# A change to a kernel

A Trainium2 kernel in raw Bass for eight cores. Each change is traced through the code before it is run; then its result is given, and at the end why.

## The inputs

From the reference program:

~~~python
kernel_name = 'mk_vit_tower_cls_d1_tok_img512_d41d87'
~~~

The reference program's inputs, by name, type and shape, before any split over the cores:

~~~text
x: float32 [16, 32, 32, 29]
cls_tok: float32 [1, 1, 512]
L0_tok_W: float32 [29, 512]
L0_attn_log_lambda: float32 [128]
L0_attn_B: float32 [128, 512]
L0_attn_C: float32 [512, 128]
L0_attn_log_dt: float32 []
L0_ffn_Wa: float32 [3, 160, 160]
L0_ffn_ba: float32 [3, 160]
L0_ffn_Ws: float32 [3, 160, 160]
L0_ffn_bs: float32 [3, 160]
~~~

## The kernel

This version passes the check below. Parts that the changes do not touch are left out, as marked.

~~~python
import math
from contextlib import ExitStack
import numpy as np
import concourse.bass as bass
from concourse import mybir
F32 = mybir.dt.float32
F32R = mybir.dt.float32r
BF16 = mybir.dt.bfloat16
I32 = mybir.dt.int32
ALU = mybir.AluOpType
ACT = mybir.ActivationFunctionType
AX = mybir.AxisListType
P = 128
CORES = 8
GROUP = 512
SLOTS = 80
SLOT_BASE = 1024.0
BLK = 32
NB = P // BLK
EPS = 1e-5
HALF = 0.5
OPC_ADD, ALU_LO, OP_START, NIB_A = 25, 16, 10, 0
IN_OP = OP_START + OPC_ADD
X_OP = 80 + OPC_ADD
FIELDS, NIB = 4, 16
RESULT = 100
OUT_LO, RES_END = 128, 192
DELTA = 2 * NIB + 1
NFEAT = 9
PIPE_ROWS = 2 * NFEAT
KF = 64
MAGIC = 1.5 * 2.0 ** 23
C_IDENT, C_NTRI, C_SLOT, C_NIBW, C_HOT, C_VAR, C_ROW, C_END = np.cumsum(
    [0, P, P, SLOTS, FIELDS * NIB, NIB, 8, 1]).tolist()
F_MAIN, F_MAIN_REM, F_REM_MAIN, F_REM, F_W3, F_B3, F_END = np.cumsum([0, 2 * P, 2 * BLK, 2 * P, P, 3 * BLK, 1]).tolist()
def position_table(seq_len, d_model):
    position = np.arange(seq_len, dtype=np.float32)[:, None]
    div_term = np.exp(np.arange(0, d_model, 2, dtype=np.float32) * (-math.log(10000.0) / d_model))
    pe = np.zeros((seq_len, d_model), dtype=np.float32)
    pe[:, 0::2] = np.sin(position * div_term)
    pe[:, 1::2] = np.cos(position * div_term)
    return pe
def constants(pe, batch):
    k = np.zeros((P, C_END), np.float32)
    i = np.arange(P)
    k[:, C_IDENT:C_NTRI] = np.eye(P)
    k[:, C_NTRI:C_SLOT] = -(i[:, None] >= i[None, :]).astype(np.float32)
    k[:, C_SLOT:C_NIBW] = SLOT_BASE + np.arange(SLOTS)
    k[:, C_NIBW:C_HOT] = np.tile(NIB - np.arange(NIB), FIELDS)
    k[:, C_HOT:C_VAR] = np.arange(NIB)
    wide = pe.astype(np.float64)
    k[:, C_VAR:C_ROW] = wide.var(axis=1).reshape(8, P).T
    k[:, C_ROW] = i < batch
    return k
def after(eng, sem, count):
    if count > 0:
        eng.wait_ge(sem, count)
def vit_layer(nc, x_rep, x_nat, bw, lam, consts, peT_in, pe, wc, cls, ffn, wf, out):
    BATCH, D = out.shape[0], out.shape[2]
    TOK = out.shape[1] - 1
    NS = P
    F = x_nat.shape[1]
    GT = GROUP
    TPG = GT // P
    TILES = TOK // P
    G = BATCH * TOK // GT
    HALVES = TILES // TPG
    DC = D // P
    RG = NS + BLK
    WARM, WARM_MORE = 7, 3
    assert D == 512 and F <= BLK - 1 and TILES == 2 * TPG
    def tiles(g):
        return TPG + 1 if g == 1 else TPG
    def tile0(g):
        return TPG * ((g - 1) // BATCH)
    def h_index(g, c):
        return c if g == 1 else 1 + TPG * (g - 1) + c
    more = []
    for g in range(1, G + 1):
        for j in range(1, -(-tiles(g) * P // SLOTS)):
            more.append((G + 1 + len(more), g, j))
    PASSES = G + len(more)
    STORES = G + 3
    ctx = ExitStack()
    with ctx:
        def sb(name, shape, dt=F32):
            return ctx.enter_context(nc.sbuf_tensor(name, shape, dt))
        def sem(name):
            return ctx.enter_context(nc.semaphore(name))
        BW = sb("BW", [P, DC, RG])
# ... lines 91 to 132 left out
        w_feat = sb("w_feat", [KF, 8, P], F32R)
        xr = sb("xr", [P, G, GT])
        xT = sb("xT", [P, G, GT], F32R)
        x_in = sb("x_in", [P, G, TPG, F])
        q_prod = sb("q_prod", [P, TPG, F])
# ... lines 138 to 141 left out
        ALL = 1 + TPG * G
# ... lines 143 to 151 left out
        marks, both = sb("marks", [P, TPG + 1, 3]), sb("both", [P, TPG + 1, 2])
# ... lines 153 to 172 left out
        bank = [ctx.enter_context(nc.psum_tensor(f"bank{n}", [P, 512], F32)) for n in range(8)]
# ... lines 174 to 191 left out
        w_hi, w_split, wf_hi, wf_split, rows_zeroed, bf_ready = (
            sem(n) for n in ("w_hi", "w_split", "wf_hi", "wf_split", "rows_zeroed", "bf_ready"))
        first_hi, first_split, x_hi, x_split, u_ready, w_doubled = (
            sem(n) for n in ("first_hi", "first_split", "x_hi", "x_split", "u_ready", "w_doubled"))
        var_summed, var_shifted, ve1_ready, sd1_ready = (sem(n) for n in ("var_summed", "var_shifted", "ve1_ready", "sd1_ready"))
        root1 = [sem(f"root1_{n}") for n in range(4)]
        state_scaled, state_turned, stateT_ready = (sem(n) for n in ("state_scaled", "state_turned", "stateT_ready"))
        h_ready, h_added, h_centre, h_squared, ve2_ready, sd2_ready, scale_done, o_scaled = (
            sem(n) for n in ("h_ready", "h_added", "h_centre", "h_squared", "ve2_ready", "sd2_ready", "scale_done", "o_scaled"))
        root2 = [sem(f"root2_{n}") for n in range(4)]
        thr_step, thr_ready, marks_done, row_masked, both_done, masks_done, active_done, sum_done = (
            sem(n) for n in ("thr_step", "thr_ready", "marks_done", "row_masked", "both_done", "masks_done", "active_done", "sum_done"))
        hits_done, max_done, nib_done, op_step, op_done, op_hi, op_split, feat_done, rows_ready = (
            sem(n) for n in ("hits_done", "max_done", "nib_done", "op_step", "op_done", "op_hi", "op_split", "feat_done", "rows_ready"))
        slots_ready, slot_done, over_step, over_ready = (
            sem(n) for n in ("slots_ready", "slot_done", "over_step", "over_ready"))
        sel_ready, gather_ready, selT_ready, gather_copied, selT_copied = (
            sem(n) for n in ("sel_ready", "gather_ready", "selT_ready", "gather_copied", "selT_copied"))
        l1_ready, l1_rem_ready, relu1, relu1_rem, l2_ready, relu2 = (
            sem(n) for n in ("l1_ready", "l1_rem_ready", "relu1", "relu1_rem", "l2_ready", "relu2"))
        y3_parts, y3_biased, y3_ready = (sem(n) for n in ("y3_parts", "y3_biased", "y3_ready"))
        y3_masked, res_done, res_rounded, res_back, delta_ready, spread_ready, o_done = (
            sem(n) for n in ("y3_masked", "res_done", "res_rounded", "res_back", "delta_ready", "spread_ready", "o_done"))
        o_stored, o_restored = sem("o_stored"), sem("o_restored")
        block = ctx.enter_context(nc.Block())
        def u_tile(c):
            return bank[0][:, c * RG:(c + 1) * RG] if c < TPG - 1 else bank[1][:, 0:RG]
        def ps_pe(k):
            return bank[(3 if k < TPG else 5) + k % 2][:, 0:RG]
        def own(g):
            return slice(h_index(g, 0), h_index(g, 0) + tiles(g))
        def rows_of(g):
            first = 1 + P * tile0(g)
            return out[(g - 1) % BATCH, first:first + GT, :].rearrange("(c p) d -> p c d", p=P)
        @block.sync
        def _(sp):
            def load_x(part, groups):
                a, b = groups
                sp.dma_start(xr[:, a:b, :], x_rep[:, a * GT:b * GT].rearrange("p (g n) -> p g n", n=GT)
                             ).then_inc(ld_xr[part], 16)
                sp.dma_start(x_in[:, a:b, :, :],
                             x_nat[a * GT:b * GT, :].rearrange("(g c p) f -> p g c f", p=P, c=TPG)).then_inc(ld_xn[part], 16)
            def load_peT(n):
                sp.dma_start(peT[:, 2 * n:2 * n + 2, :, :], peT_in[:, 2 * n:2 * n + 2, :, :]).then_inc(ld_peT[n], 16)
            def load_pe(n):
                sp.dma_start(pe_sb[:, 2 * n:2 * n + 2, :],
                             pe[2 * P * n:2 * P * (n + 1), :].rearrange("(c p) d -> p c d", p=P)).then_inc(ld_pe[n], 16)
            sp.dma_start(lam_sb[:, :], lam).then_inc(ld_lam, 16)
            sp.dma_start(BW[:, :, :], bw).then_inc(ld_bw, 16)
            load_peT(0)
            sp.dma_start(xr[:, 0, :], x_rep[:, 0:GT]).then_inc(ld_xr[0], 16)
            load_peT(1)
            sp.dma_start(k_sb[:, :], consts).then_inc(ld_k, 16)
            sp.dma_start(x_in[:, 0, :, :], x_nat[0:GT, :].rearrange("(c p) f -> p c f", p=P)).then_inc(ld_xn[0], 16)
            sp.dma_start(cls_sb[:, :], cls).then_inc(ld_cls, 16)
            sp.dma_start(wc_sb[:, :], wc).then_inc(ld_wc, 16)
            load_pe(0)
            load_x(1, (1, 2))
            load_peT(2)
            load_pe(1)
            sp.dma_start(wf_sb[:, :, :], wf).then_inc(ld_wf, 16)
            load_peT(3)
            sp.dma_start(ffn_sb[:, :], ffn).then_inc(ld_ffn, 16)
            load_pe(2)
            load_pe(3)
            load_x(2, (2, G))
            for g in range(1, G):
                sp.wait_ge(o_done, g)
                sp.dma_start(rows_of(g), o_sb[:, h_index(g, 0):h_index(g, TPG), :]).then_inc(o_stored, 16)
                if g == 1:
                    sp.dma_start(out[:, 0, :], o_sb[0:BATCH, TPG, :]).then_inc(o_stored, 16)
            sp.wait_ge(o_scaled, G)
            mine = slice(h_index(G, 0), h_index(G, TPG))
            for cols in (slice(0, OUT_LO), slice(RES_END, D)):
                sp.dma_start(rows_of(G)[:, :, cols], o_sb[:, mine, cols]).then_inc(o_stored, 16)
            sp.wait_ge(o_done, G)
            sp.dma_start(rows_of(G)[:, :, OUT_LO:RES_END], o_sb[:, mine, OUT_LO:RES_END]).then_inc(o_stored, 16)
            sp.wait_ge(o_stored, 16 * STORES)
            sp.wait_ge(over_ready, 1)
            again = sp.value_load(over_flag[0:1, 0:1], min_val=0, max_val=1)
            with sp.If(again > 0):
                sp.wait_ge(o_done, PASSES)
                for g in range(1, G + 1):
                    sp.dma_start(rows_of(g)[:, :, OUT_LO:RES_END],
                                 o_sb[:, h_index(g, 0):h_index(g, TPG), OUT_LO:RES_END]).then_inc(o_restored, 16)
                sp.dma_start(out[:, 0, :], o_sb[0:BATCH, TPG, :]).then_inc(o_restored, 16)
                sp.wait_ge(o_restored, 16 * (G + 1))
            sp.nop()
        @block.gpsimd
        def _(pool):
            g_ = nc.gpsimd
            g_.iota(t_row[:, :], pattern=[[1, TOK]], base=0, channel_multiplier=0,
                    allow_small_or_imprecise_dtypes=True).then_inc(t_ready, 1)
            g_.memset(ones_bf[:, :], 1.0)
            pool.wait_ge(ld_bw, 16)
            g_.tensor_copy(BW2[:, :, 0:NS], BW[:, :, 0:NS])
            g_.tensor_scalar(BW2[:, :, NS:RG], BW[:, :, NS:RG], 2.0, None, ALU.mult).then_inc(w_doubled, 1)
            g_.memset(feat_rows[:, :, :].bitcast(F32), 0.0).then_inc(rows_zeroed, 1)
            pool.wait_ge(rows_zeroed, 1)
            def split_x(g):
                pool.wait_ge(ld_xr[min(g - 1, 2)], 16)
                g_.tensor_scalar(xT[:, g - 1, :], xr[:, g - 1, :], 1.0, None, ALU.mult).then_inc(x_hi, 1)
                pool.wait_ge(x_hi, g - 1)
                g_.tensor_tensor(xT[64:P, g - 1, :], xr[64:P, g - 1, :], xT[64:P, g - 1, :].bitcast(F32), ALU.subtract
                                 ).then_inc(x_split, 1)
                pool.wait_ge(x_split, g - 1)
            split_x(2)
            pool.wait_ge(ld_k, 16)
            g_.tensor_copy(ntri_bf[:, :], k_sb[:, C_NTRI:C_SLOT]).then_inc(bf_ready, 1)
            pool.wait_ge(bf_ready, 1)
            pool.wait_ge(wf_hi, 1)
            r = slice(BLK, KF)
            g_.tensor_tensor(w_feat[r, :, :], wf_sb[r, :, :], w_feat[r, :, :].bitcast(F32), ALU.subtract).then_inc(wf_split, 1)
            pool.wait_ge(wf_split, 1)
            for g in range(1, G + 1):
                if g + 2 <= G:
                    split_x(g + 2)
                nt, T, mine = tiles(g), slice(0, tiles(g)), own(g)
                pool.wait_ge(root2[3], g)
                g_.tensor_scalar(out_scale[:, mine], rs2[:, 3, T], 1.0, None, ALU.add)
                g_.tensor_tensor(out_bias[:, mine], h_neg[:, mine], rs2[:, 3, T], ALU.mult).then_inc(scale_done, 1)
                g_.tensor_tensor(op_c[:, T, :], h1[:, mine, X_OP:X_OP + 2], h_neg[:, mine].unsqueeze(2).to_broadcast([P, nt, 2]), ALU.add
                                 ).then_inc(op_step, 1)
                pool.wait_ge(op_step, g)
                g_.tensor_tensor(op_y[:, T, :], op_c[:, T, :], rs2[:, 3, T].unsqueeze(2).to_broadcast([P, nt, 2]), ALU.mult
                                 ).then_inc(op_done, 1)
                pool.wait_ge(op_done, g)
                after(pool, rows_ready, g - 1)
                g_.tensor_copy(feat[:, T, 4:8:2], op_y[:, T, :]).then_inc(op_hi, 1)
                pool.wait_ge(op_hi, g)
                g_.tensor_tensor(feat[:, T, 5:8:2], op_y[:, T, :], feat[:, T, 4:8:2].bitcast(F32), ALU.subtract).then_inc(op_split, 1)
                if g < G:
                    pool.wait_ge(slot_done, g)
                    after(pool, gather_ready, g - 2)
                    after(pool, selT_ready, g - 2)
                    for c in range(nt):
                        ins = g_.tensor_scalar(sel[:, g % 2, c, :], slot_no, slot_of[:, h_index(g, c):h_index(g, c) + 1], None, ALU.is_equal)
                    ins.then_inc(sel_ready, 1)
        @block.scalar
        def _(act):
            a = nc.scalar
            act.wait_ge(ld_lam, 16)
            a.activation(lam_sb[:, 0:2 + NS], lam_sb[:, 0:2 + NS], ACT.Exp).then_inc(lam_exp, 1)
            for n in range(HALVES):
                mine = slice(TPG * n, TPG * (n + 1))
                act.wait_ge(clip_done, 2 * n + 1)
                a.activation(weight[:, mine, :], weight[:, mine, :], ACT.Exp).then_inc(decay_exp, 1)
                act.wait_ge(clip_done, 2 * n + 2)
                a.activation(ratio[:, GT * n:GT * (n + 1)], ratio[:, GT * n:GT * (n + 1)], ACT.Exp, scale=-1.0).then_inc(decay_exp, 1)
                if n == 0:
                    act.wait_ge(ld_xr[0], 16)
                    a.copy(xT[:, 0, :], xr[:, 0, :]).then_inc(first_hi, 1)
            def copy_pe(k):
                act.wait_ge(pe_proj, k + 1)
                a.copy(pe_u[:, k, :], ps_pe(k)).then_inc(pe_copied, 1)
            def sqrt1(g):
                act.wait_ge(ve1_ready, g)
                a.activation(sd1[:, :], ve1[:, :], ACT.Sqrt).then_inc(sd1_ready, 1)
            def sqrt2(g):
                act.wait_ge(ve2_ready, g)
                a.activation(sd2[:, 0:tiles(g)], ve2[:, 0:tiles(g)], ACT.Sqrt).then_inc(sd2_ready, 1)
            def square(g, c):
                i = h_index(g, c)
                act.wait_ge(h_added, i + 1)
                a.activation(o_sb[:, i, :], h1[:, i, :], ACT.Square, bias=h_sum[:, i:i + 1], scale=-float(D), accum_out=h_sq[:, i:i + 1]
                             ).then_inc(h_squared, 1)
            def scale_out(g, which):
                act.wait_ge(scale_done, g)
                for c in which:
                    i = h_index(g, c)
                    ins = a.activation(o_sb[:, i, :], h1[:, i, :], ACT.Identity, bias=out_bias[:, i:i + 1], scale=out_scale[:, i:i + 1])
                if c == tiles(g) - 1:
                    ins.then_inc(o_scaled, 1)
            def copy_gather(n, g):
                act.wait_ge(gather_ready, n)
                a.copy(featT[:, :], ps_c[0:KF, P:P + SLOTS])
                if tiles(g) > TPG:
                    after(act, spread_ready, n - 1)
                    a.copy(selT[:, TPG, :], ps_c[0:SLOTS, 3 * P:4 * P])
                after(act, y3_masked, n - 1)
                a.copy(slot_mask[:, :], ps_c[0:SLOTS, 2 * P:2 * P + 2]).then_inc(gather_copied, 1)
            def hidden1(n):
                act.wait_ge(l1_ready, n)
                a.activation(hid1[:, 0:4, :], ps_hid, ACT.Relu).then_inc(relu1, 1)
                act.wait_ge(l1_rem_ready, n)
                a.activation(hid1[:, 4, :], ps_c[:, 0:SLOTS], ACT.Relu).then_inc(relu1_rem, 1)
            def copy_selT(n):
                act.wait_ge(selT_ready, n)
                after(act, spread_ready, n - 1)
                a.copy(selT[:, 0:TPG, :], ps_sel[0:SLOTS, :].rearrange("p (c t) -> p c t", t=P)).then_inc(selT_copied, 1)
            def hidden2(n):
                act.wait_ge(l2_ready, n)
                after(act, y3_parts, n - 1)
                a.activation(hid2[:, :, :], ps_hid[:, 0:3, :], ACT.Relu).then_inc(relu2, 1)
            def bias_y3(n):
                act.wait_ge(ld_ffn, 16)
                act.wait_ge(y3_parts, n)
                after(act, y3_ready, n - 1)
                a.activation(y3[:, :], ps_c[0:3 * BLK, 0:SLOTS], ACT.Identity, bias=b3).then_inc(y3_biased, 1)
            copy_pe(0)
            copy_pe(1)
            act.wait_ge(ones_ready, 1)
            a.activation(root_of_one[:, :], mean_ones[:, 0:1], ACT.Sqrt)
            copy_pe(2)
            act.wait_ge(cls_step, 3)
            a.activation(cls_sd[:, :], cls_ve[:, :], ACT.Sqrt).then_inc(cls_root, 1)
            copy_pe(3)
            sqrt1(1)
            for k in range(TPG, TPG + 2):
                copy_pe(k)
            act.wait_ge(ld_wf, 16)
            a.copy(w_feat[:, :, :], wf_sb[:, :, :]).then_inc(wf_hi, 1)
            for s in range(G + 1):
                g, e = s + 1, s + 2
                if s == 0:
                    square(g, 0)
                    sqrt1(e)
                    square(g, 1)
                    square(g, 2)
                    square(g, 3)
                    square(g, TPG)
                    sqrt2(g)
                    copy_pe(TPG + 2)
                    copy_pe(TPG + 3)
                    scale_out(g, range(tiles(g)))
                elif s < G - 1:
                    square(g, 0)
                    sqrt1(e)
                    square(g, 1)
                    copy_gather(s, s)
                    square(g, 2)
                    hidden1(s)
                    square(g, 3)
                    sqrt2(g)
                    copy_selT(s)
                    hidden2(s)
                    bias_y3(s)
                    scale_out(g, range(tiles(g)))
                elif s == G - 1:
                    square(g, 0)
                    square(g, 1)
                    copy_gather(s, s)
                    square(g, 2)
                    hidden1(s)
                    square(g, 3)
                    sqrt2(g)
                    hidden2(s)
                    bias_y3(s)
                    copy_selT(s)
                    scale_out(g, range(tiles(g)))
                else:
                    copy_gather(s, s)
                    hidden1(s)
                    copy_selT(s)
                    hidden2(s)
                    bias_y3(s)
            act.wait_ge(over_ready, 1)
            again = act.value_load(over_flag[0:1, 0:1], min_val=0, max_val=1)
            with act.If(again > 0):
                for n, g, j in more:
                    copy_gather(n, g)
                    hidden1(n)
                    copy_selT(n)
                    hidden2(n)
                    bias_y3(n)
            act.nop()
        @block.vector
        def _(dve):
            v = nc.vector
            v.memset(mean_ones[:, :], 1.0 / D).then_inc(ones_ready, 1)
            v.memset(ones5[:, :], 1.0)
            v.memset(feat[:, :, NFEAT - 1:NFEAT].bitcast(F32), 1.0)
            dve.wait_ge(lam_exp, 1)
            v.tensor_scalar(log_decay[:, :], lam_sb[:, 0:2 + NS], lam_sb[:, 1:2], -1.0, ALU.mult, ALU.mult).then_inc(ld_step, 1)
            v.tensor_scalar(rate[:, :], lam_sb[:, 0:1], lam_sb[:, 1:2], 0.0, ALU.mult, ALU.max).then_inc(ld_step, 1)
            dve.wait_ge(ld_step, 2)
            v.tensor_scalar(log_decay[:, :], log_decay[:, :], 0.0, None, ALU.min).then_inc(ld_step, 1)
            def clip(n):
                for c in range(TPG * n, TPG * (n + 1)):
                    ins = v.tensor_scalar(weight[:, c, :], log_decay[:, 2:2 + NS], t_col[:, c:c + 1], -30.0, ALU.mult, ALU.max)
                ins.then_inc(clip_done, 1)
            def clip_turned(n):
                cols = slice(GT * n, GT * (n + 1))
                v.tensor_scalar(ratio[:, cols], t_row[:, cols], log_decay[:, 0:1], 30.0, ALU.mult, ALU.add).then_inc(room_left, 1)
                dve.wait_ge(room_left, n + 1)
                v.tensor_scalar(ratio[:, cols], ratio[:, cols], rate[:, 0:1], 0.0, ALU.min, ALU.max).then_inc(clip_done, 1)
            dve.wait_ge(ld_step, 3)
            clip(0)
            dve.wait_ge(w_mean_ready, 1)
            v.reduce_sum(w_mean[:, :], bank[6][:, 0:DC * BLK].rearrange("p (c f) -> p f c", c=DC), axis=AX.X).then_inc(w_mean_sum, 1)
            dve.wait_ge(w_mean_sum, 1)
            v.tensor_tensor(W4T[:, :, :, :], BW[:, :, NS:RG].unsqueeze(2).to_broadcast([P, DC, NB, BLK]),
                            w_mean[:, :].unsqueeze(1).unsqueeze(1).to_broadcast([P, DC, NB, BLK]), ALU.subtract
                            ).then_inc(w_centred, 1)
            dve.wait_ge(t_ready, 1)
            clip_turned(0)
            clip(1)
            clip_turned(1)
            dve.wait_ge(first_hi, 1)
            v.tensor_tensor(xT[64:P, 0, :], xr[64:P, 0, :], xT[64:P, 0, :].bitcast(F32), ALU.subtract).then_inc(first_split, 1)
            dve.wait_ge(decay_exp, 1)
            v.tensor_scalar(weight[:, 0:TPG, :], weight[:, 0:TPG, :], 1e6, 1.0, ALU.mult, ALU.min).then_inc(weight_ready, 1)
            dve.wait_ge(r_ready, 1)
            v.tensor_copy(r_x[:, :], bank[5][:, 0:RG]).then_inc(r_part, 1)
            dve.wait_ge(r_part, 1)
            for r in (slice(BLK, 2 * BLK), slice(3 * BLK, P)):
                v.tensor_tensor(r_x[r, :], bank[5][r, 0:RG], r_x[r, :].bitcast(F32), ALU.subtract).then_inc(r_split, 1)
            dve.wait_ge(decay_exp, 3)
            v.tensor_scalar(weight[:, TPG:TILES, :], weight[:, TPG:TILES, :], 1e6, 1.0, ALU.mult, ALU.min).then_inc(weight_ready, 1)
            def cls_mean():
                dve.wait_ge(ld_cls, 16)
                v.bn_stats(cls_st[:, :], cls_sb[:, 0:D]).then_inc(cls_step, 1)
                dve.wait_ge(cls_step, 1)
                v.bn_aggr(cls_mv[:, :], cls_st[:, :]).then_inc(cls_step, 1)
                dve.wait_ge(cls_step, 2)
                v.tensor_scalar(clsT[:, :], cls_sb[:, D:D + DC], cls_mv[:, 0:1], None, ALU.subtract).then_inc(clsT_ready, 1)
                v.tensor_scalar(cls_ve[:, :], cls_mv[:, 1:2], EPS, None, ALU.add).then_inc(cls_step, 1)
            def cls_norm(k):
                if k == 0:
                    dve.wait_ge(cls_root, 1)
                    v.reciprocal(cls_r[:, 0:1], cls_sd[:, :]).then_inc(cls_step, 1)
                elif k == 1:
                    dve.wait_ge(cls_step, 4)
                    v.tensor_tensor(cls_r[:, 1:2], cls_r[:, 0:1], cls_r[:, 0:1], ALU.mult).then_inc(cls_step, 1)
                elif k == 2:
                    dve.wait_ge(cls_step, 5)
                    v.scalar_tensor_tensor(cls_r[:, 2:3], cls_r[:, 1:2], -0.5, cls_ve[:, :], ALU.mult, ALU.mult).then_inc(cls_step, 1)
                else:
                    dve.wait_ge(cls_step, 6)
                    v.scalar_tensor_tensor(cls_r[:, 3:4], cls_r[:, 2:3], 1.5, cls_r[:, 0:1], ALU.add, ALU.mult).then_inc(cls_step, 1)
            def cls_carry():
                dve.wait_ge(cls_step, 7)
                dve.wait_ge(cls_state, 1)
                v.tensor_tensor(carry_cls[:, :], bank[7][:, 0:1], cls_r[:, 3:4], ALU.mult).then_inc(cls_step, 1)
                dve.wait_ge(cls_step, 8)
                v.tensor_copy(stateT_cls[:, :], carry_cls[:, 0:1].to_broadcast([P, P])).then_inc(cls_ready, 1)
            def u_var(g):
                dve.wait_ge(u_ready, g)
                dve.wait_ge(ld_xn[min(g - 1, 2)], 16)
                for c in range(TPG):
                    ins = v.scalar_tensor_tensor(q_prod[:, c, :], u_tile(c)[:, NS:NS + F], 1.0 / D, x_in[:, g - 1, c, :],
                                                 ALU.mult, ALU.mult, accum_out=q_sum[:, c:c + 1])
                ins.then_inc(var_summed, 1)
            def u_var_pe(g):
                t0 = tile0(g)
                dve.wait_ge(var_summed, g)
                v.tensor_tensor(ve1[:, :], q_sum[:, :], var_pe[:, t0:t0 + TPG], ALU.add).then_inc(var_shifted, 1)
            def u_var_eps(g):
                dve.wait_ge(var_shifted, g)
                v.tensor_scalar(ve1[:, :], ve1[:, :], 0.0, EPS, ALU.max, ALU.add).then_inc(ve1_ready, 1)
            def newton(k, sems, n, t, sd, ve, nt):
                if k:
                    dve.wait_ge(sems[k - 1], n)
                if k == 0:
                    ins = v.reciprocal(t[:, 0, 0:nt], sd)
                elif k == 1:
                    ins = v.tensor_tensor(t[:, 1, 0:nt], t[:, 0, 0:nt], t[:, 0, 0:nt], ALU.mult)
                elif k == 2:
                    ins = v.scalar_tensor_tensor(t[:, 2, 0:nt], t[:, 1, 0:nt], -0.5, ve, ALU.mult, ALU.mult)
                else:
                    ins = v.scalar_tensor_tensor(t[:, 3, 0:nt], t[:, 2, 0:nt], 1.5, t[:, 0, 0:nt], ALU.add, ALU.mult)
                ins.then_inc(sems[k], 1)
            def newton1(k, g):
                if k == 0:
                    dve.wait_ge(sd1_ready, g)
                newton(k, root1, g, rs1, sd1[:, :], ve1[:, :], TPG)
            def newton2(k, g):
                nt = tiles(g)
                if k == 0:
                    dve.wait_ge(sd2_ready, g)
                    after(dve, op_done, g - 1)
                newton(k, root2, g, rs2, sd2[:, 0:nt], ve2[:, 0:nt], nt)
            def u_scale(g, c):
                if c == 0:
                    dve.wait_ge(root1[3], g)
                    after(dve, state_turned, TPG * (g - 2))
                ins = v.scalar_tensor_tensor(state_in[:, g % 2, c, :], u_tile(c)[:, 0:NS], rs1[:, 3, c:c + 1],
                                             weight[:, tile0(g) + c, :], ALU.mult, ALU.mult)
                ins.then_inc(state_scaled, 1)
            def recur(g, part):
                cols = slice(part * GT // 2, (part + 1) * GT // 2)
                first = tile0(g) * P
                dve.wait_ge(state_turned, TPG * g)
# ... lines 575 to 582 left out
                if part == 0:
                    after(dve, h_ready, h_index(g - 2, tiles(g - 2)) if g > 2 else 0)
                v.tensor_tensor_scan(stateT[:, g % 2, cols], ratio[:, first + cols.start:first + cols.stop], ps_scan[:, cols],
                                     start, ALU.mult, ALU.add).then_inc(stateT_ready, 1)
            def h_add(g, c):
                i = h_index(g, c)
                dve.wait_ge(h_ready, i + 1)
                base = pe_sb[:, tile0(g) + c, :] if c < TPG else cls_sb[:, 0:D]
                if c < TPG:
                    dve.wait_ge(ld_pe[(tile0(g) + c) // 2], 16)
                v.scalar_tensor_tensor(h1[:, i, :], ps_h[i % 2][:, :], 1.0, base, ALU.mult, ALU.add,
                                       accum_out=h_sum[:, i:i + 1]).then_inc(h_added, 1)
            def h_eps(g):
                dve.wait_ge(h_squared, h_index(g, tiles(g) - 1) + 1)
                v.tensor_scalar(ve2[:, 0:tiles(g)], h_sq[:, own(g)], 1.0 / D ** 3, EPS, ALU.mult, ALU.add).then_inc(ve2_ready, 1)
                v.tensor_scalar(h_neg[:, own(g)], h_sum[:, own(g)], -1.0 / D, None, ALU.mult).then_inc(h_centre, 1)
            def h_norm(g):
                T, mine = slice(0, tiles(g)), own(g)
                dve.wait_ge(root2[3], g)
                dve.wait_ge(h_centre, g)
                v.scalar_tensor_tensor(thr[:, T], ve2[:, T], HALF, rs2[:, 3, T], ALU.mult, ALU.mult).then_inc(thr_step, 1)
                dve.wait_ge(thr_step, g)
                v.tensor_tensor(thr[:, T], thr[:, T], h_neg[:, mine], ALU.subtract).then_inc(thr_ready, 1)
            def mark_active(g):
                nt, T, mine = tiles(g), slice(0, tiles(g)), own(g)
                dve.wait_ge(thr_ready, g)
                v.tensor_tensor(marks[:, T, :], h1[:, mine, 0:3], thr[:, T].unsqueeze(2).to_broadcast([P, nt, 3]), ALU.is_gt
# ... lines 610 to 633 left out
            def features(g, k):
                nt, T, mine = tiles(g), slice(0, tiles(g)), own(g)
                if k == 0:
                    dve.wait_ge(hits_done, g)
# ... lines 638 to 656 left out
            def number_slots(g):
                nt, T = tiles(g), slice(0, tiles(g))
                dve.wait_ge(slots_ready, g)
                v.scalar_tensor_tensor(slot_of[:, own(g)], active[:, T], SLOT_BASE, ps_sel[:, 0:nt], ALU.mult, ALU.add
                                       ).then_inc(slot_done, 1)
                v.tensor_scalar(over[:, g - 1:g], ps_sel[:, 8:9], float(SLOTS), None, ALU.is_gt).then_inc(over_step, 1)
            def select(n, c, slots, nt):
                if c == 0:
                    dve.wait_ge(slot_done, n)
                    dve.wait_ge(gather_ready, n - 1)
                    dve.wait_ge(selT_ready, n - 2)
                ins = v.tensor_scalar(sel[:, n % 2, c, :], slot_no, slots[:, c:c + 1], None, ALU.is_equal)
                if c == nt - 1:
                    ins.then_inc(sel_ready, 1)
# ... lines 671 to 693 left out
            def add_result(n, g):
                nt = tiles(g)
                dve.wait_ge(spread_ready, n)
                dve.wait_ge(o_scaled, g)
                cols = o_sb[:, own(g), OUT_LO:OUT_LO + DELTA]
                v.scalar_tensor_tensor(cols, ps_c[:, 0:nt * DELTA].rearrange("p (c k) -> p c k", k=DELTA), 2.0, cols,
                                       ALU.mult, ALU.add).then_inc(o_done, 1)
            cls_mean()
            dve.wait_ge(ld_wc, 16)
            v.tensor_copy(w_x[:, :], W4).then_inc(w_hi, 1)
            dve.wait_ge(w_hi, 1)
            for r in (slice(BLK, 2 * BLK), slice(3 * BLK, P)):
                v.tensor_tensor(w_x[r, :], W4[r, :], w_x[r, :].bitcast(F32), ALU.subtract).then_inc(w_split, 1)
            dve.wait_ge(ld_k, 16)
            u_var(1)
# ... lines 709 to 728 left out
            for s in range(G + 1):
# ... lines 730 to 780 left out
                    mark_active(g)
                    h_add(e, 0)
                    features(g, 0)
                    if e < G:
                        u_var(e + 1)
                    result(s, 0)
                    number_slots(g)
                    result(s, 1)
                    if e < G:
                        u_var_pe(e + 1)
                    features(g, 1)
                    result(s, 2)
                    if e < G:
                        u_var_eps(e + 1)
                    features(g, 2)
                    result(s, 3)
                    result(s, 4)
                    h_add(e, 1)
                    features(g, 3)
                    add_result(s, s)
                elif s == G - 1:
                    h_add(g, 2)
                    h_add(g, 3)
                    h_eps(g)
                    newton2(0, g)
                    newton2(1, g)
                    newton2(2, g)
                    newton2(3, g)
                    h_norm(g)
                    mark_active(g)
                    features(g, 0)
                    result(s, 0)
                    result(s, 1)
                    features(g, 1)
                    result(s, 2)
                    features(g, 2)
                    result(s, 3)
                    result(s, 4)
                    features(g, 3)
                    number_slots(g)
                    add_result(s, s)
                else:
                    select(s, 0, slot_of[:, own(s)], tiles(s))
                    select(s, 1, slot_of[:, own(s)], tiles(s))
                    select(s, 2, slot_of[:, own(s)], tiles(s))
                    select(s, 3, slot_of[:, own(s)], tiles(s))
                    result(s, 0)
                    result(s, 1)
                    result(s, 2)
                    result(s, 3)
                    result(s, 4)
                    add_result(s, s)
                if g == G:
                    dve.wait_ge(over_step, G)
                    v.reduce_max(over_any[:, :], over[:, :], axis=AX.X).then_inc(over_step, 1)
                    dve.wait_ge(over_step, G + 1)
                    v.tensor_copy(over_flag[:, :], over_any[:, :]).then_inc(over_ready, 1)
            dve.wait_ge(over_ready, 1)
            again = dve.value_load(over_flag[0:1, 0:1], min_val=0, max_val=1)
            with dve.If(again > 0):
                dve.wait_ge(o_stored, 16 * STORES)
                for n, g, j in more:
                    v.tensor_scalar(slot_more[:, 0:tiles(g)], slot_of[:, own(g)], float(-SLOTS * j), None, ALU.add
                                    ).then_inc(slot_done, 1)
                    for c in range(tiles(g)):
                        select(n, c, slot_more, tiles(g))
                    for k in range(5):
                        result(n, k)
                    add_result(n, g)
            v.memset(over_any[:, :], 0.0)
        @block.tensor
        def _(pe_):
            t = nc.tensor
            pe_.wait_ge(ones_ready, 1)
            for _ in range(WARM):
                t.matmul(bank[7][:, 0:P], mean_ones[:, :], mean_ones[:, :], start=True, stop=True)
            pe_.wait_ge(ld_bw, 16)
            t.matmul(bank[6][:, 0:DC * BLK], mean_ones[:, :], BW[:, :, NS:RG], start=True, stop=True).then_inc(w_mean_ready, 1)
            for _ in range(WARM_MORE):
                t.matmul(bank[7][:, 0:P], mean_ones[:, :], mean_ones[:, :], start=True, stop=True)
            def project_pe(k):
                pe_.wait_ge(w_doubled, 1)
                pe_.wait_ge(ld_peT[k // 2], 16)
                if k % TPG >= 2:
                    pe_.wait_ge(pe_copied, k - 1)
                for c in range(DC):
                    ins = t.matmul(ps_pe(k), peT[:, k, c, :], BW2[:, c, :], start=(c == 0), stop=(c == DC - 1))
                ins.then_inc(pe_proj, 1)
            def embed(g, c):
                if c == 0:
                    if g == 1:
                        pe_.wait_ge(ld_k, 16)
                        pe_.wait_ge(first_split, 1)
                        pe_.wait_ge(r_split, 2)
                    else:
                        pe_.wait_ge(x_split, g - 1)
                        pe_.wait_ge(state_scaled, TPG * (g - 1))
                pe_.wait_ge(pe_copied, tile0(g) + c + 1)
                t.matmul(u_tile(c), ident, pe_u[:, tile0(g) + c, :], start=True, stop=False)
                ins = t.matmul(u_tile(c), xT[:, g - 1, c * P:(c + 1) * P], r_x[:, :], start=False, stop=True)
                if c == TPG - 1:
                    ins.then_inc(u_ready, 1)
            def scan(g):
                after(pe_, stateT_ready, 2 * (g - 1))
                for c in range(TPG):
                    pe_.wait_ge(state_scaled, TPG * (g - 1) + c + 1)
                    t.transpose(ps_scan[:, c * P:(c + 1) * P], state_in[:, g % 2, c, :], ident).then_inc(state_turned, 1)
            def hidden(g, c):
                i = h_index(g, c)
                if c < TPG:
                    pe_.wait_ge(stateT_ready, 2 * (g - 1) + 2 * c // TPG + 1)
                after(pe_, h_added, i - 1)
                if c < TPG:
                    t.matmul(ps_h[i % 2][:, :], xT[:, g - 1, c * P:(c + 1) * P], w_x[:, :], start=True, stop=False)
                    t.matmul(ps_h[i % 2][:, :], stateT[:, g % 2, c * P:(c + 1) * P], CT, start=False, stop=True
                             ).then_inc(h_ready, 1)
                else:
                    pe_.wait_ge(cls_ready, 1)
                    t.matmul(ps_h[i % 2][:, :], stateT_cls[:, :], CT, start=True, stop=True).then_inc(h_ready, 1)
            def keep_busy(n):
                pe_.wait_ge(h_added, h_index(G, TPG) - 1)
                for _ in range(n):
                    t.matmul(ps_h[h_index(G, TPG) % 2][:, :], xT[:, G - 1, 0:P], w_x[:, :], start=True, stop=True)
            def count(g):
                nt = tiles(g)
                pe_.wait_ge(bf_ready, 1)
                pe_.wait_ge(sum_done, g)
                after(pe_, selT_copied, g - 1)
                t.matmul(ps_sel[:, 0:nt], ntri_bf[:, :], active[:, 0:nt], start=True, stop=False)
                t.matmul(ps_sel[:, 0:nt], ones_bf[:, :], active_sum[:, 0:nt], start=False, stop=True)
                t.matmul(ps_sel[:, 8:9], ones_bf[:, :], active_sum[:, nt - 1:nt], start=True, stop=True).then_inc(slots_ready, 1)
            def gather(n, g):
                nt = tiles(g)
                pe_.wait_ge(rows_ready, g)
                pe_.wait_ge(sel_ready, n)
                after(pe_, o_done, n - 1)
                for c in range(nt):
                    t.matmul(ps_c[0:KF, P:P + SLOTS], feat_rows[:, h_index(g, c), :], sel[:, n % 2, c, :],
                             start=(c == 0), stop=(c == nt - 1))
                if nt > TPG:
                    t.transpose(ps_c[0:SLOTS, 3 * P:4 * P], sel[:, n % 2, TPG, :].bitcast(F32), ident)
                for c in range(nt):
                    ins = t.matmul(ps_c[0:SLOTS, 2 * P:2 * P + 2], sel[:, n % 2, c, :], masks[:, h_index(g, c), :],
                                   start=(c == 0), stop=(c == nt - 1))
                ins.then_inc(gather_ready, 1)
            def turn_selection(n, g):
                after(pe_, selT_copied, n - 1)
                for c in range(TPG):
                    ins = t.transpose(ps_sel[0:SLOTS, c * P:(c + 1) * P], sel[:, n % 2, c, :].bitcast(F32), ident)
                ins.then_inc(selT_ready, 1)
            def layer1(n):
                pe_.wait_ge(gather_copied, n)
                for k in range(5):
                    ins = t.matmul(ps_hid[:, k, :] if k < 4 else ps_c[:, 0:SLOTS], w_feat[:, k, :], featT[:, :], start=True, stop=True)
                    if k == 3:
                        ins.then_inc(l1_ready, 1)
                ins.then_inc(l1_rem_ready, 1)
            def layer2(n):
                pe_.wait_ge(relu1, n)
                for q in range(2):
                    o = ps_hid[:, q, :]
                    t.matmul(o, w_feat[:, 5 + q, :], featT[:, :], start=True, stop=False)
                    for m in range(2):
                        t.matmul(o, w2_main[:, m, :], hid1[:, 2 * q + m, :], start=False, stop=False)
                    if q == 0:
                        pe_.wait_ge(relu1_rem, n)
                    t.matmul(o, w2_rem_main[:, q, :], hid1[:, 4, :], start=False, stop=True)
                o = ps_hid[:, 2, :]
                t.matmul(o, w_feat[:, 7, :], featT[:, :], start=True, stop=False)
                t.matmul(o, w2_rem, hid1[:, 4, :], start=False, stop=False)
                for k in range(4):
                    ins = t.matmul(ps_hid[BLK * k:BLK * (k + 1), 2, :], w2_main_rem[:, k % 2, :], hid1[:, k, :],
                                   start=False, stop=True)
                ins.then_inc(l2_ready, 1)
            def layer3(n):
                pe_.wait_ge(relu2, n)
                for k in range(3):
                    ins = t.matmul(ps_c[BLK * k:BLK * (k + 1), 0:SLOTS], w3[:, k, :], hid2[:, k, :], start=True, stop=True)
                ins.then_inc(y3_parts, 1)
            def turn_result(n):
                pe_.wait_ge(y3_biased, n)
                t.transpose(ps_c[0:SLOTS, 0:3 * BLK], y3[:, :], ident[0:3 * BLK, 0:3 * BLK]).then_inc(y3_ready, 1)
            def spread(n, g):
                pe_.wait_ge(delta_ready, n)
                pe_.wait_ge(selT_copied, n)
                for c in range(tiles(g)):
                    ins = t.matmul(ps_c[:, c * DELTA:(c + 1) * DELTA], selT[:, c, :], delta[:, 0:DELTA], start=True, stop=True)
                ins.then_inc(spread_ready, 1)
            pe_.wait_ge(w_centred, 1)
            for c in range(DC):
                ins = t.matmul(bank[5][:, 0:RG], W4T[:, c, :, :].rearrange("p n f -> p (n f)"), BW[:, c, :],
# ... lines 972 to 1063 left out
def ffn_layout(Wa, ba, Ws, bs):
# ... lines 1065 to 1070 left out
    for m, (wm, bm) in enumerate(pipes):
        main[:, m, :] = wm[1, 0:P, 0:P].T
        main_rem[:, m, :] = wm[1, P:, 0:P].T
        for q in range(2):
            k = 2 * q + m
            r = slice(BLK * k, BLK * (k + 1))
            rem_main[r, q, :] = wm[1, 0:P, P:].T
            rem[r, r] = wm[1, P:, P:].T
            for chunk, cols, rows in ((k, slice(0, P), slice(0, P)), (4, r, slice(P, P + BLK))):
                for d in range(2):
                    f = wf[d, NFEAT * m:NFEAT * (m + 1), chunk, cols]
                    f[q], f[q + 2] = wm[0, rows, NIB_A], wm[0, rows, NIB_A + 1]
                    f[4] = f[5] = wm[0, rows, IN_OP]
# ... lines 1084 to 1088 left out
        for o, row, q in ((0, RESULT, 0), (1, RESULT, 1), (2, RESULT + 1, 1)):
            r = slice(BLK * (2 * q + m), BLK * (2 * q + m + 1))
            w3[:, q, 2 * o + m] = wm[2, row, 0:P]
            w3[r, 2, 2 * o + m] = wm[2, row, P:]
# ... lines 1093 to 1096 left out
def kernel(x, cls_tok, L0_tok_W, L0_attn_log_lambda, L0_attn_B, L0_attn_C, L0_attn_log_dt,
# ... lines 1098 to 1104 left out
    W, B, C = np.asarray(L0_tok_W), np.asarray(L0_attn_B), np.asarray(L0_attn_C)
    cls_row = np.asarray(cls_tok).reshape(-1)
    D, NS = W.shape[1], B.shape[0]
    DC = D // P
    def chunks(a):
        return a.T.reshape(DC, P, -1).transpose(1, 0, 2)
# ... lines 1111 to 1114 left out
    lam[:, 1] = np.asarray(L0_attn_log_dt)
    lam[:, 2:2 + NS] = np.asarray(L0_attn_log_lambda)[None, :]
    lam[:, 2 + NS:] = 1 + np.arange(tok).reshape(-1, P).T
    pe = position_table(tok, D)
    pe_centred = (pe.astype(np.float64) - pe.astype(np.float64).mean(axis=1, keepdims=True)).astype(np.float32)
    ffn, wf = ffn_layout(*(np.asarray(a) for a in (L0_ffn_Wa, L0_ffn_ba, L0_ffn_Ws, L0_ffn_bs)))
    shared = {
# ... lines 1122 to 1126 left out
        "wc": np.concatenate([np.tile(W_pad, (NB, 1)), C.T], axis=1),
        "cls": np.concatenate([np.tile(cls_row[None, :], (P, 1)), cls_row.reshape(DC, P).T], axis=1),
# ... lines 1129 to 1133 left out
    for c in range(CORES):
# ... lines 1135 to 1138 left out
        maps.append(dict(x_rep=np.tile(x_pad, (NB, 1)), x_nat=x_nat, **shared))
    names = ("x_rep", "x_nat", "bw", "lam", "consts", "peT", "pe", "wc", "cls", "ffn", "wf")
    args = [nc.dram_tensor(f"in_{n}", maps[0][n].shape, F32, kind="ExternalInput").ap() for n in names]
    out = nc.dram_tensor("out", (share, tok + 1, D), F32, kind="ExternalOutput").ap()
# ... lines 1143 to 1146 left out
~~~

## The check

Each version is built for the chip and then run in the instruction-level simulator with its race detector on. The run must end, and the outputs must be finite and agree with the reference within bounds. A version can fail by a data race, a semaphore race, a deadlock, NaN or inf, wrong values, a read of memory that it has not written, or a refusal by the build. The simulator fills memory that was never written with NaN and refuses most reads of bytes that still belong to an earlier tile.

## Change 1, to the kernel above

~~~diff
--- before.py
+++ after.py
@@ -290,11 +290,13 @@
             pool.wait_ge(rows_zeroed, 1)
             def split_x(g):
                 pool.wait_ge(ld_xr[min(g - 1, 2)], 16)
-                g_.tensor_scalar(xT[:, g - 1, :], xr[:, g - 1, :], 1.0, None, ALU.mult).then_inc(x_hi, 1)
-                pool.wait_ge(x_hi, g - 1)
-                g_.tensor_tensor(xT[64:P, g - 1, :], xr[64:P, g - 1, :], xT[64:P, g - 1, :].bitcast(F32), ALU.subtract
-                                 ).then_inc(x_split, 1)
-                pool.wait_ge(x_split, g - 1)
+                for c in range(TPG):
+                    cols, n = slice(P * c, P * (c + 1)), TPG * (g - 2) + c + 1
+                    g_.tensor_scalar(xT[:, g - 1, cols], xr[:, g - 1, cols], 1.0, None, ALU.mult).then_inc(x_hi, 1)
+                    pool.wait_ge(x_hi, n)
+                    g_.tensor_tensor(xT[64:P, g - 1, cols], xr[64:P, g - 1, cols], xT[64:P, g - 1, cols].bitcast(F32), ALU.subtract
+                                     ).then_inc(x_split, 1)
+                    pool.wait_ge(x_split, n)
             split_x(2)
             pool.wait_ge(ld_k, 16)
             g_.tensor_copy(ntri_bf[:, :], k_sb[:, C_NTRI:C_SLOT]).then_inc(bf_ready, 1)
@@ -413,10 +415,11 @@
                     sqrt2(g)
                     copy_pe(TPG + 2)
                     copy_pe(TPG + 3)
-                    scale_out(g, range(tiles(g)))
+                    scale_out(g, range(2))
+                    sqrt1(e + 1)
+                    scale_out(g, range(2, tiles(g)))
                 elif s < G - 1:
                     square(g, 0)
-                    sqrt1(e)
                     square(g, 1)
                     copy_gather(s, s)
                     square(g, 2)
@@ -426,7 +429,10 @@
                     copy_selT(s)
                     hidden2(s)
                     bias_y3(s)
-                    scale_out(g, range(tiles(g)))
+                    scale_out(g, range(2))
+                    if e < G:
+                        sqrt1(e + 1)
+                    scale_out(g, range(2, tiles(g)))
                 elif s == G - 1:
                     square(g, 0)
                     square(g, 1)
@@ -873,7 +879,7 @@
                         pe_.wait_ge(first_split, 1)
                         pe_.wait_ge(r_split, 2)
                     else:
-                        pe_.wait_ge(x_split, g - 1)
+                        pe_.wait_ge(x_split, TPG * (g - 1))
                         pe_.wait_ge(state_scaled, TPG * (g - 1))
                 pe_.wait_ge(pe_copied, tile0(g) + c + 1)
                 t.matmul(u_tile(c), ident, pe_u[:, tile0(g) + c, :], start=True, stop=False)
~~~

### Trace

1. The diff, hunk by hunk.
- Pool `split_x`: one round per group becomes four rounds of 128 columns. It touches `xT`, `xr`, and the counts of `x_hi` and `x_split`.
- ACT, s = 0: `scale_out` is cut into `range(2)` and `range(2, tiles(g))`, with `sqrt1(e + 1)` between. It touches `sd1`, `ve1`, `sd1_ready`, `o_sb`, `o_scaled`.
- ACT, middle s: the early `sqrt1(e)` is removed. The same cut is made, with `sqrt1(e + 1)` guarded by `if e < G`.
- PE `embed`: the wait `x_split >= g - 1` becomes `TPG * (g - 1)`.

2. Counts in `split_x`, with TPG = 4. Group 2 gives n = 4*0+c+1 = 1..4, group 3 gives 5..8, and group G gives 4(G-2)+1..4(G-1). Each round increments `x_hi` once and `x_split` once. Group 2 is the first caller (`split_x(2)`), the loop gives `split_x(g + 2)` for g = 1..G-2, and so groups 2..G run in order once each. Thus before each wait exactly n increments have been issued, and the wait can be met only by all of them. Group 1 uses `first_hi` and `first_split`, so it adds nothing.

3. Could PE read `xT` too early? `embed(2)` waits for 4, `embed(3)` for 8, `embed(G)` for 4(G-1): each is the last round's value for that group. Pool waits for each `x_split` value before the next round, so the count cannot arrive out of order. Later reads in `hidden` and `keep_busy` come behind `embed` and its users. No other printed line waits on `x_hi` or `x_split`.

4. The Pool read after write. The subtract reads `xT[64:P, g - 1, cols]`, which the `tensor_scalar` just before wrote. The Trainium skill's GPSIMD page says consecutive Pool instructions are not a barrier between cores and asks for a semaphore wait; `pool.wait_ge(x_hi, n)` stands there. The subtract works in place on equal start partitions (64 for all operands). The four column ranges 0:128, 128:256, 256:384 and 384:512 cover GT = 512. Dtypes, memories and the F32R output are those of the old instructions, with a shorter free dimension. `TPG` and `P` are in scope, and the name `n` is local.

5. Which `sqrt1` calls now run? Before the loop: 1. At s = 0: `sqrt1(e)` = 2, kept at its place after `square(g, 0)`, then `sqrt1(e + 1)` = 3. At s = 1, e = 3: 4. At s = G-3, e = G-1: G. At s = G-2, e = G, so the guard skips. The list is 1..G once each, in order, so `sd1_ready` still reaches g for `newton1(0, g)`. With `TILES == 2 * TPG`, G = 2*BATCH. If BATCH were 1, the kept `sqrt1(2)` at s = 0 would need tiles 4..7 of `pe_copied`, while `copy_pe(6)` comes later on ACT; the passing order therefore implies BATCH >= 2 and G >= 4, and 3 exists.

6. Can the moved `sqrt1(e + 1)` stop ACT for ever? It waits for `ve1_ready >= e + 1`. In a middle trip DVE issues `u_var(e + 1)` after `features(g, 0)`, `u_var_pe(e + 1)` after `result(s, 1)`, and `u_var_eps(e + 1)` after `result(s, 2)`. What those need from ACT in trip s is the four `square(g, c)`, `copy_gather(s)`, `hidden1`, `copy_selT`, `hidden2`, `bias_y3(s)` and `sqrt2(g)`: all stand before the new place. `add_result(s, s)`, which needs `o_scaled >= s`, comes later on DVE and uses the previous group's value anyway. Nothing DVE does before `u_var_eps(e + 1)` needs `scale_out(g, 2..)`.

7. The PE side of that wait. `u_var(e + 1)` needs `u_ready`, so `embed(e + 1)`, which needs `state_scaled >= 4e`: the `u_scale(e)` set. That needs `newton1(e)` and so `sqrt1(e)`, which has now run one trip earlier. It also needs `x_split` for group g+2, done by Pool at the head of its trip g, ahead of the `scale_done` that `scale_out(g, range(2))` awaits. `pe_copied` up to 8 is complete, since `copy_pe(TPG + 3)` precedes `sqrt1(3)` at s = 0. No ring is seen.

8. The s = 0 DVE order and the start of the middle branch are left out, within lines 730 to 780; PE's order is left out too. For s = 1 the old ACT waited for `ve1_ready >= 3`, while the visible tail of the middle trip makes e+1 = 4 there. So group 3's variance precedes that tail, most plausibly at s = 0. If it were placed at the head of DVE trip 1 behind `h_eps(2)`, ACT's `square(2, ...)` would be stuck behind `sqrt1(3)`. The shared shape of the trips speaks against this, but the lines are not printed.

9. Does `sqrt1(e + 1)` overwrite `sd1` while `newton1(0, e)` reads it? The reciprocal increments `root1[0]`, DVE waits for it in `newton1(1, e)`, and `u_scale` waits for `root1[3]`. `embed(e + 1)` waits for `state_scaled` of group e, so `ve1_ready = e + 1` comes after that reciprocal completed. The ACT write is ordered behind it.

10. Does `ve1` change under the read by ACT or by `newton1(2, ...)`? The next writer is `u_var_pe(e + 2)`, behind `u_var(e + 2)`, `embed(e + 2)`, `state_scaled` of group e+1 and hence `newton1(e + 1)` and its `sd1_ready` wait. That chain covers both reads.

11. The cut `scale_out`. The first half ends at c = 1, where `c == tiles(g) - 1` is false (3 or 4), so it gives no increment. The second half ends at c = 3, or 4 for g = 1, and gives the one `o_scaled`. ACT's queue is strict FIFO as the Trainium skill's PSUM page has it, and the increment stays on the last writer of the same engine, as before. The repeated `scale_done` wait is harmless. `sqrt1` touches neither `o_sb` nor `out_scale`.

12. Weighing: arithmetic is unchanged and the counts agree. The riskiest new access is the early `sd1` write, closed by `act.wait_ge(ve1_ready, g)` with the `state_scaled` chain behind it. The remaining doubt is a deadlock if the unseen s = 0 order on DVE or PE places group 3 late. A pass is expected.

Verdict before the run: it passes the check (chance of passing: 86 in 100).

### Result

The version passed the check. It also gave the right result on a Trainium2 chip.

## Why change 1 passed

A near version failed with a data race:

~~~text
RaceCondition: Serialization hazard (Pool instruction with Q7 core 4 reading SBUF partitions 64-79 then Pool instruction with Q7 core 0 reading SBUF partitions 64-79): the earlier instruction is Pool instruction #14 and engine Pool is only synchronized with Pool instructions through #11 when the current instruction issues; two Q7 cores both reading, or both writing, the same 16 SBUF partitions at the same time can corrupt data and hang the Pool engine (seen on trn2 hardware). Make the Pool engine wait for the earlier instruction's completion before it issues the current one.
Earlier instruction:
[cut]
~~~

From that version to this one:

~~~diff
--- before.py
+++ after.py
@@ -292,12 +292,10 @@
                 pool.wait_ge(ld_xr[min(g - 1, 2)], 16)
                 for c in range(TPG):
-                    cols = slice(P * c, P * (c + 1))
+                    cols, n = slice(P * c, P * (c + 1)), TPG * (g - 2) + c + 1
                     g_.tensor_scalar(xT[:, g - 1, cols], xr[:, g - 1, cols], 1.0, None, ALU.mult).then_inc(x_hi, 1)
-                for c in range(TPG):
-                    cols = slice(P * c, P * (c + 1))
-                    pool.wait_ge(x_hi, TPG * (g - 2) + c + 1)
-                    ins = g_.tensor_tensor(xT[64:P, g - 1, cols], xr[64:P, g - 1, cols], xT[64:P, g - 1, cols].bitcast(F32), ALU.subtract)
-                ins.then_inc(x_split, 1)
-                pool.wait_ge(x_split, g - 1)
+                    pool.wait_ge(x_hi, n)
+                    g_.tensor_tensor(xT[64:P, g - 1, cols], xr[64:P, g - 1, cols], xT[64:P, g - 1, cols].bitcast(F32), ALU.subtract
+                                     ).then_inc(x_split, 1)
+                    pool.wait_ge(x_split, n)
             split_x(2)
             pool.wait_ge(ld_k, 16)
@@ -882,5 +880,5 @@
                         pe_.wait_ge(r_split, 2)
                     else:
-                        pe_.wait_ge(x_split, g - 1)
+                        pe_.wait_ge(x_split, TPG * (g - 1))
                         pe_.wait_ge(state_scaled, TPG * (g - 1))
                 pe_.wait_ge(pe_copied, tile0(g) + c + 1)
~~~

The place most likely to break was the run of small Pool instructions in `split_x`. A `tensor_scalar` over `xT[:, g - 1, cols]` starts at partition 0, so Q7 core 4 serves partitions 64-79. The subtract starts at `xT[64:P, ...]`, so there core 0 serves 64-79. The deciding rule comes from the message: two cores both reading, or both writing, the same 16 partitions at once is a hazard, and Pool must wait for the earlier instruction's completion. Columns do not enter it.

The near version issued four copies and then four subtracts, with `pool.wait_ge(x_hi, TPG * (g - 2) + c + 1)` before each subtract. For group 2 the first subtract thus waited for one copy only, while the later copies could still be reading partitions 64-79 from core 4. The message fits: the earlier instruction is #14 and Pool is synchronized only through #11. Likely #11 is the first copy and #14 the fourth; the ids are not mapped in print.

In this version each round is copy, `pool.wait_ge(x_hi, n)`, subtract, `pool.wait_ge(x_split, n)`. The first wait finishes the copy before the shifted subtract starts; the second finishes the subtract before the next copy. Four increments per group match `pe_.wait_ge(x_split, TPG * (g - 1))`.

The trace in hindsight. Steps 2 and 4 decided it: every round's counts are exact, and the `x_hi` wait stands between copy and subtract. Step 4 rests on the stale-read rule alone; the shared-partition rule of the message is not named there, nor is the `x_split` wait's part in holding back the next copy, though step 3 notes that Pool waits each round. Step 12 misplaces the weight: it calls the early `sd1` write the riskiest new access, while the near version failed in the Pool rounds.

Step 8 rested on the left-out DVE order at s = 0 and called group 3's place "most plausibly at s = 0". The pass settles that doubt: no deadlock arises from the moved `sqrt1(e + 1)`. Step 7 leaned on PE's order, left out as well.

To carry over. When a Pool instruction is cut into column pieces and another Pool instruction starts at a different partition, check that a completion wait covers every earlier piece on shared partitions, in both directions, even where columns are disjoint.
